# Transformer decoder layer: rotary self-attention, context mixing, sign-weight linear with clipping

A Trainium2 kernel in raw Bass, and a series of changes to it. Each change is traced through the code, then its result is given.

The kernel first transposes the projection weights and keeps them as pairs of fp16 halves whose sum carries the value. `project` then takes 8 blocks of 512 tokens: the Vector engine normalises into `xh`, the Tensor engine transposes and multiplies, and the Scalar engine copies PSUM into the four slots of `raw`. The Pool engine forms the four rotary products in `prod`, the Vector engine combines them, and the results are split into fp16 halves in `pair` and stored to DRAM. `attend` and `tail` follow with softmax attention, the output projection, the context stage and the clipped linear stage. Each engine runs its own instruction stream, and counting semaphores such as `raw_ok`, `prod_ok`, `phi` and `plo` order every hand-over between them.

## The inputs

The reference program's inputs, by name, type and shape:

~~~text
x: float32 [2, 2048, 512]
ctx_1024: float32 [2, 77, 512]
L0_attn_W_q: float32 [512, 512]
L0_attn_W_k: float32 [512, 512]
L0_attn_W_v: float32 [512, 512]
L0_attn_W_o: float32 [512, 512]
L0_ffn_weights: float32 [512, 512]
L0_ffn_scale: float32 [512]
L0_ffn_bias: float32 [512]
~~~

## The kernel

This version passes the check below. Parts that the changes do not touch are left out, as marked.

~~~python
from contextlib import ExitStack
import numpy as np
import concourse.bass as bass
from concourse import mybir
F32 = mybir.dt.float32
F16 = mybir.dt.float16
ALU = mybir.AluOpType
ACT = mybir.ActivationFunctionType
AX_X = mybir.AxisListType.X
P = 128
B, S, D = 2, 2048, 512
H = 16
DK = D // H
T = 77
NTOK = B * S
CH = D // P
BLK = 512
TB = BLK // P
NBLK = NTOK // BLK
WS = 64.0
EPS = 1e-5
CLIP = 100.0
SM_SCALE = 1.0 / float(np.sqrt(np.float32(DK)))
KT = S // P
UQ = 1024
NU = B * H * S // UQ
NSTEP = NU * KT
SR = 3 * DK
MR = SR
AHEAD = 22
NP = 8
POOL_TILES = (0, 1, 3, 4, 6, 7, 9, 10, 12, 13)
TBLK = 256
def after(eng, sem, count):
    if isinstance(count, int) and count <= 0:
        return
    eng.wait_ge(sem, count)
def apart(eng, passed, *waits):
    for sem, c in waits:
        after(eng, sem, c)
    eng.sem_inc(passed)
def decoder_layer(nc, x, ctx_in, wq, wk, wv, wo, wf, fscale, fbias, ident_in, cos_in, sin_in, out):
    r_scr = nc.dram_tensor("r_scr", (2, UQ), F32, kind="Internal").ap()
    q_scr = nc.dram_tensor("q_scr", (B, 2, D, S), F16, kind="Internal").ap()
    k_scr = nc.dram_tensor("k_scr", (B, 2, D, S), F16, kind="Internal").ap()
    att_scr = nc.dram_tensor("att_scr", (B, D, S), F32, kind="Internal").ap()
# ... lines 47 to 49 left out
    with ExitStack() as top:
        def sb(name, shape, dt, st=top):
            return st.enter_context(nc.sbuf_tensor(name, shape, dt))
        def sem(name, st=top):
            return st.enter_context(nc.semaphore(name))
        ps = top.enter_context(nc.psum_tensor("ps", [P, 8, 512], F32))
# ... lines 56 to 75 left out
def weights(nc, sb, sem, ps, wT, ident, cos, sin, xin, tab_in, x_in, wq, wk, wv, x_t, ident_in, cos_in, sin_in):
    with ExitStack() as st:
# ... lines 78 to 83 left out
        NB = 8
        mats = ("wq", "wk", "wv")
        jobs = [(m, c) for m in range(3) for c in range(CH)]
        def dst(j, half):
            m, c = jobs[j]
            return in_order(m, wT[mats[m]][:, half, c, :], "p (e r) -> p e r")
        def src(j):
            return in_order(jobs[j][0], ps[:, j % NB, :], "p (r e) -> p e r")
        def in_order(m, a, pattern):
            return a.rearrange(pattern, e=2) if m < 2 else a
        with nc.Block() as block:
            @block.sync
            def _(sp):
                sp.dma_start(ident[:, :], ident_in).then_inc(id_in, 16)
                for i, w in enumerate((wq, wk, wv)):
                    sp.dma_start(wraw[:, i, :, :], w.rearrange("(o p) i -> p o i", p=P)).then_inc(w_in[i], 16)
                for b in range(B):
                    sp.dma_start(xin[:, b, :, :], x_t[b, 0]).then_inc(x_in[b], 16)
                sp.dma_start(cos[:, :], cos_in).then_inc(tab_in, 16)
                sp.dma_start(sin[:, :], sin_in).then_inc(tab_in, 16)
            @block.tensor
            def _(pe):
                pe.wait_ge(id_in, 16)
                for j, (m, c) in enumerate(jobs):
                    if c == 0:
                        pe.wait_ge(w_in[m], 16)
                    if j >= NB:
                        pe.wait_ge(hi_done, j - NB + 1)
                        pe.wait_ge(lo_done, j - NB + 1)
                    for o in range(CH):
                        ins = pe.transpose(ps[:, j % NB, o * P:(o + 1) * P], wraw[:, m, o, c * P:(c + 1) * P], ident[:, :])
                    ins.then_inc(turned, 1)
            @block.scalar
            def _(act):
                for j in range(len(jobs)):
                    act.wait_ge(turned, j + 1)
                    act.activation(dst(j, 0), src(j), ACT.Copy, scale=WS).then_inc(hi_done, 1)
            @block.vector
            def _(dve):
                for j in range(len(jobs)):
                    dve.wait_ge(hi_done, j + 1)
                    dve.scalar_tensor_tensor(dst(j, 1), src(j), WS, dst(j, 0), ALU.mult, ALU.subtract).then_inc(lo_done, 1)
class late_weights:
    def __init__(self, sb, sem, ps, wT, wfT, ctxT, ctxr, ident, fsc, fbi, ctx_in, wo, wf, fscale, fbias, st):
# ... lines 128 to 142 left out
    def bank(self, j):
        return self.bank0 + j % self.nbank
    def dst(self, j, half):
# ... lines 146 to 150 left out
        return self.ctxT[:, c, half, :, :]
    def src(self, j):
        bank = self.ps[:, self.bank(j), :]
        return bank.rearrange("p (c t) -> p c t", c=CH)[:, :, 0:T] if self.jobs[j][0] == "ctx" else bank
# ... lines 155 to 160 left out
    def turn(self, pe):
        ps, ident = self.ps, self.ident
        for j, (m, c) in enumerate(self.jobs):
            if j == 0:
                pe.wait_ge(self.w_in[0], 16)
            elif m == "ctx":
                pe.wait_ge(self.c_in, 16)
            elif m == "wf":
                pe.wait_ge(self.signed, 1)
            if j >= self.nbank:
                pe.wait_ge(self.hi_done, j - self.nbank + 1)
                pe.wait_ge(self.lo_done, min(j - self.nbank, CH + B - 1) + 1)
            for o in range(CH):
                if m == "ctx":
                    ins = pe.transpose(ps[:, self.bank(j), o * P:o * P + T], self.craw[:, c, o * P:(o + 1) * P], ident[0:T, 0:T])
                else:
                    ins = pe.transpose(ps[:, self.bank(j), o * P:(o + 1) * P], self.wraw[:, 0 if m == "wo" else 1, o, c * P:(c + 1) * P],
                                       ident[:, :])
            ins.then_inc(self.turned, 1)
    def high(self, act):
        for j, (m, _) in enumerate(self.jobs):
            act.wait_ge(self.turned, j + 1)
            act.activation(self.dst(j, 0), self.src(j), ACT.Copy, scale=1.0 if m == "wf" else WS).then_inc(self.hi_done, 1)
    def early(self, act, dve):
        if act is not None:
            act.wait_ge(self.c_in, 16)
            for b in range(B):
                act.activation(self.ctxr[:, b, 0, :], self.craw[:, b, :], ACT.Copy, scale=WS).then_inc(self.c_hi, 1)
        if dve is not None:
            dve.wait_ge(self.w_in[1], 16)
            dve.tensor_scalar(self.wraw[:, 1, :, :], self.wraw[:, 1, :, :], 0.0, 0.5, ALU.is_ge, ALU.subtract).then_inc(self.signed, 1)
            for b in range(B):
                dve.wait_ge(self.c_hi, b + 1)
                dve.scalar_tensor_tensor(self.ctxr[:, b, 1, :], self.craw[:, b, :], WS, self.ctxr[:, b, 0, :], ALU.mult, ALU.subtract)
            dve.wait_ge(self.sc_in, 32)
            dve.tensor_scalar(self.fsc[:, :], self.fsc[:, :], 2.0, None, ALU.mult)
    def low(self, dve):
        for j, (m, _) in enumerate(self.jobs):
            if m != "wf":
                dve.wait_ge(self.hi_done, j + 1)
                dve.scalar_tensor_tensor(self.dst(j, 1), self.src(j), WS, self.dst(j, 0), ALU.mult, ALU.subtract).then_inc(self.lo_done, 1)
def project(nc, sb, sem, ps, wT, ident, v_all, cos, sin, xin, tab_in, x_in, x_t, q_scr, k_scr):
    NT = 2 * CH
    with ExitStack() as st:
        xh = sb("xh", [P, TB, D], F32, st)
        xT = sb("xT", [P, 2, 2, CH, BLK], F16, st)
        stat = sb("stat", [P, TB, 6], F32, st)
        mv = sb("mv", [P, TB, 2], F32, st)
        var = sb("var", [P, TB], F32, st)
        std = sb("std", [P, TB], F32, st)
        rstd = sb("rstd", [P, TB], F32, st)
        raw = sb("raw", [P, 4, BLK], F32, st)
        prod = sb("prod", [P, 4, BLK], F32, st)
        pair = sb("pair", [P, 2, 2, BLK], F16, st)
        stats = sem("stats", st)
        aggr = sem("aggr", st)
        var_ok = sem("var_ok", st)
        std_ok = sem("std_ok", st)
        rstd_ok = sem("rstd_ok", st)
        normed = sem("normed", st)
        turned = sem("turned1", st)
        xhi = sem("xhi", st)
        xlo = sem("xlo", st)
        proj = sem("proj", st)
        raw_ok = sem("raw_ok", st)
        prod_ok = sem("prod_ok", st)
        ro_ok = sem("ro_ok", st)
        phi = sem("phi", st)
        plo = sem("plo", st)
        stored = [sem(f"stored{i}", st) for i in range(2)]
        vps = sem("vps", st)
        v_ok = sem("v_ok", st)
        dve_passed = sem("dve_passed", st)
        pool_passed = sem("pool_passed", st)
        def columns(o):
            return o // CH, (o % 2) * (D // 2) + (o % CH) // 2 * P
        def loop(eng, body):
            for b in range(B):
                body(0, b)
            with eng.Fori(1, NBLK // 2) as i:
                for b in range(B):
                    body(i, b)
        with nc.Block() as block:
            @block.sync
            def _(sp):
                def body(i, b):
                    n = 2 * i + b
                    for o in range(NT):
                        g = NT * n + o
                        m, c0 = columns(o)
                        scr = (q_scr, k_scr)[m]
                        for half, ok in ((0, phi), (1, plo)):
                            sp.wait_ge(ok, g + 1)
                            sp.dma_start(scr[b, half, c0:c0 + P, bass.ds(i * BLK, BLK)],
                                         pair[:, o % 2, half, :]).then_inc(stored[o % 2], 16)
                def load(i, b):
                    n = 2 * i + b
                    sp.wait_ge(normed, TB * (n - 1))
                    sp.dma_start(xin[:, b, :, :], x_t[b, i]).then_inc(x_in[b], 16)
                with sp.Fori(0, NBLK // 2 - 1) as i:
                    for b in range(B):
                        load(i + 1, b)
                        body(i, b)
                for b in range(B):
                    body(NBLK // 2 - 1, b)
                for o in range(2):
                    sp.wait_ge(stored[o], 16 * NT * NBLK)
            @block.vector
            def _(dve):
                def norm(i, b):
                    n = 2 * i + b
                    dve.wait_ge(x_in[b], 16 * (i + 1))
                    for t in range(TB):
                        dve.bn_stats(stat[:, t, :], xin[:, b, t, :]).then_inc(stats, 1)
                    apart(dve, dve_passed, (stats, TB * (n + 1)))
                    for t in range(TB):
                        dve.bn_aggr(mv[:, t, :], stat[:, t, :]).then_inc(aggr, 1)
                    dve.wait_ge(aggr, TB * (n + 1))
                    dve.tensor_scalar(var[:, :], mv[:, :, 1], EPS, None, ALU.add).then_inc(var_ok, 1)
                    dve.wait_ge(std_ok, n + 1)
                    dve.reciprocal(rstd[:, :], std[:, :]).then_inc(rstd_ok, 1)
                    dve.wait_ge(rstd_ok, n + 1)
                    after(dve, turned, CH * n)
                    for t in range(TB):
                        dve.tensor_scalar(xh[:, t, :], xin[:, b, t, :], mv[:, t, 0:1], rstd[:, t:t + 1],
                                          ALU.subtract, ALU.mult).then_inc(normed, 1)
                def low(i, b):
                    n = 2 * i + b
                    for c in range(CH):
                        dve.wait_ge(xhi, CH * n + c + 1)
                        dve.tensor_tensor(xT[:, b, 1, c, :], ps[:, c % 2, :], xT[:, b, 0, c, :], ALU.subtract).then_inc(xlo, 1)
                def rope(i, b):
                    n = 2 * i + b
                    for o in range(NT + 1):
                        if o < NT:
                            g = NT * n + o
                            e = o % 2
                            dve.wait_ge(prod_ok, 2 * g + 2)
                            dve.tensor_tensor(prod[:, 2 * e, :], prod[:, 2 * e, :], prod[:, 2 * e + 1, :],
                                              ALU.add if e else ALU.subtract).then_inc(ro_ok, 1)
                        if o >= 1:
                            g = NT * n + o - 1
                            dve.wait_ge(phi, g + 1)
                            dve.tensor_tensor(pair[:, (o - 1) % 2, 1, :], prod[:, 2 * ((o - 1) % 2), :], pair[:, (o - 1) % 2, 0, :],
                                              ALU.subtract).then_inc(plo, 1)
                norm(0, 0)
                low(0, 0)
                norm(0, 1)
                low(0, 1)
                rope(0, 0)
                with dve.Fori(1, NBLK // 2) as i:
                    norm(i, 0)
                    low(i, 0)
                    rope(i - 1, 1)
                    norm(i, 1)
                    low(i, 1)
                    rope(i, 0)
                rope(NBLK // 2 - 1, 1)
            @block.tensor
            def _(pe):
                def turn(i, b):
                    n = 2 * i + b
                    pe.wait_ge(normed, TB * (n + 1))
                    for c in range(CH):
                        g = CH * n + c
                        after(pe, xhi, g - 1)
                        after(pe, xlo, g - 1)
                        for t in range(TB):
                            ins = pe.transpose(ps[:, c % 2, t * P:(t + 1) * P], xh[:, t, c * P:(c + 1) * P], ident[:, :])
                        ins.then_inc(turned, 1)
                def three(dst, lhs, rhs):
                    k = 0
                    for c in range(CH):
                        for a, r in ((0, 0), (0, 1), (1, 0)):
                            ins = pe.matmul(dst, lhs(a, c), rhs(r, c), start=(k == 0), stop=(k == 3 * CH - 1))
                            k += 1
                    return ins
                def multiply(i, b):
                    n = 2 * i + b
                    pe.wait_ge(xlo, CH * (n + 1))
                    for o in range(NT):
                        g = NT * n + o
                        m, c0 = columns(o)
                        w = wT[("wq", "wk")[m]]
                        after(pe, raw_ok, g - 1)
                        three(ps[:, 2 + o % 2, :], lambda a, c: w[:, a, c, c0:c0 + P],
                              lambda r, c: xT[:, b, r, c, :]).then_inc(proj, 1)
                    for t in range(TB):
                        g = TB * n + t
                        after(pe, v_ok, g - 1)
                        three(ps[:, 6 + t % 2, :], lambda a, c: xT[:, b, a, c, t * P:(t + 1) * P],
                              lambda r, c: wT["wv"][:, r, c, :]).then_inc(vps, 1)
                turn(0, 0)
                turn(0, 1)
                multiply(0, 0)
                with pe.Fori(1, NBLK // 2) as i:
                    turn(i, 0)
                    multiply(i - 1, 1)
                    turn(i, 1)
                    multiply(i, 0)
                multiply(NBLK // 2 - 1, 1)
            @block.scalar
            def _(act):
                def high(i, b):
                    n = 2 * i + b
                    act.wait_ge(var_ok, n + 1)
                    act.activation(std[:, :], var[:, :], ACT.Sqrt).then_inc(std_ok, 1)
                    after(act, vps, TB * (n - 1))
                    for c in range(CH):
                        act.wait_ge(turned, CH * n + c + 1)
                        act.activation(xT[:, b, 0, c, :], ps[:, c % 2, :], ACT.Copy).then_inc(xhi, 1)
                def split(g, o):
                    act.wait_ge(ro_ok, g + 1)
                    if not (isinstance(g, int) and g < 2):
                        act.wait_ge(stored[o % 2], 16 * (g - o % 2))
                    act.activation(pair[:, o % 2, 0, :], prod[:, 2 * (o % 2), :], ACT.Copy).then_inc(phi, 1)
                def evacuate(i, b):
                    n = 2 * i + b
                    for o in range(NT):
                        g = NT * n + o
                        act.wait_ge(proj, g + 1)
                        after(act, prod_ok, 4 * (NT // 2 * n + o // 2 - 1))
                        act.activation(raw[:, o % 4, :], ps[:, 2 + o % 2, :], ACT.Copy, scale=1.0 / WS).then_inc(raw_ok, 1)
                        if o >= 2:
                            split(g - 2, o - 2)
                    for t in range(TB):
                        act.wait_ge(vps, TB * n + t + 1)
                        act.activation(v_all[:, b * H:(b + 1) * H, i * TB + t, :],
                                       ps[:, 6 + t % 2, :].rearrange("p (h d) -> p h d", h=H), ACT.Copy, scale=1.0 / WS).then_inc(v_ok, 1)
                        if t < 2:
                            split(NT * (n + 1) - 2 + t, NT - 2 + t)
                high(0, 0)
                high(0, 1)
                evacuate(0, 0)
                with act.Fori(1, NBLK // 2) as i:
                    high(i, 0)
                    evacuate(i - 1, 1)
                    high(i, 1)
                    evacuate(i, 0)
                evacuate(NBLK // 2 - 1, 1)
            @block.gpsimd
            def _(pool):
                pool.wait_ge(tab_in, 32)
                def body(i, b):
                    n = 2 * i + b
                    for o in range(0, NT, 2):
                        g = NT * n + o
                        even, odd = raw[:, o % 4, :], raw[:, o % 4 + 1, :]
                        table = {t: a[:, bass.ds(i * BLK, BLK)] for t, a in (("cos", cos), ("sin", sin))}
                        for k, (src, t) in enumerate(((even, "cos"), (odd, "sin"), (odd, "cos"), (even, "sin"))):
                            if k == 0:
                                pool_waits = [(raw_ok, g + 2)]
                            if k % 2 == 0:
                                pool_waits += [(phi, g + k // 2 - 1), (plo, g + k // 2 - 1)]
                            else:
                                pool_waits = []
                            if pool_waits:
                                apart(pool, pool_passed, *pool_waits)
                            pool_waits = []
                            pool.tensor_tensor(prod[:, k, :], src, table[t], ALU.mult).then_inc(prod_ok, 1)
                loop(pool, body)
def attend(nc, sb, sem, ps, ident, v_all, q_scr, k_scr, r_scr, att_scr, late):
    UH = S // UQ
    QT = UQ // P
    KB = S // 512
    HS = UH * KT
    QB = UQ // 4
    NPA = len(POOL_TILES) - 1
    ITER = 2 * HS
    NHEAD = B * H
    UNITS = ITER // KT
    with ExitStack() as st:
        late.buffers(st)
        qs = sb("qs", [MR + 1, 2, S], F16, st)
        ks = sb("ks", [MR + 1, 2, S], F16, st)
        vh = sb("vh", [P, 2, KT, DK], F32, st)
        ones = sb("ones", [P, DK], F32, st)
        psum_p = sb("psum_p", [P, 2, UQ], F32, st)
        pr = sb("pr", [P, NP, UQ], F32, st)
        rmax = sb("rmax", [P, QT, KB], F32, st)
        m8 = sb("m8", [P, QT], F32, st)
        mrow = sb("mrow", [QT, P], F16, st)
        od = sb("od", [P, 2, 2 * QB], F32, st)
        d8 = sb("d8", [P, UQ // P], F32, st)
# ... lines 445 to 469 left out
        SC, MX, OV, MISC = 0, 4, 6, 7
        def head_of(s):
            return (s // HS) % 2
# ... lines 473 to 485 left out
        with nc.Block() as block:
            @block.gpsimd
            def _(pool):
                pool.memset(ones[:, :], 1.0).then_inc(init, 1)
                pool.wait_ge(init, 1)
                pool.memset(ks[MR:MR + 1, :, :], 1.0).then_inc(init, 1)
                pool.wait_ge(init, 2)
                def step(it, s):
                    k, u = s % KT, UNITS * it + s // KT
                    if k in POOL_TILES[1:]:
                        n = POOL_TILES.index(k)
                        pool.wait_ge(ex, ITER * it + s + 1)
                        acc = psum_p[:, (s // KT) % 2, :]
                        if n == 1:
                            after(pool, rs_all, u - 1)
                            first = pr[:, (s - k + POOL_TILES[0]) % NP, :]
                        else:
                            after(pool, ps_p, NPA * u + n - 1)
                            first = acc
                        pool.tensor_tensor(acc, first, pr[:, s % NP, :], ALU.add).then_inc(ps_p, 1)
                sweep(pool, step)
            @block.sync
            def _(sp):
                def load(b, i, par):
                    EH = DK // 2
# ... lines 511 to 543 left out
                late.load(sp)
                def heads(b, i, last):
                    base = H // 2 * b + i
                    nb, ni = (b + 1, 0) if isinstance(i, int) and i + 1 == H // 2 else (b, i + 1)
# ... lines 548 to 567 left out
            def _(pe):
                pe.wait_ge(init, 2)
                def maxima(it, s):
# ... lines 571 to 574 left out
                    if s % HS == 0:
                        pe.wait_ge(qk_in[par], 192 * (it + 1 + (0 if s < ITER else 1)))
                    for j in range(2):
                        idx = 2 * k + j
# ... lines 579 to 581 left out
                        pe.matmul(ps[:, MX + j, :], qs[0:SR, par, q0:q0 + P], ks[0:SR, par, kb * 512:(kb + 1) * 512],
                                  start=True, stop=True).then_inc(mx, 1)
                def turn_max(it, s):
                    if s % KT != 1:
# ... lines 586 to 645 left out
            def _(act):
                def evacuate(u, p):
                    act.wait_ge(rs_all, u)
                    after(act, on_ok, u - 2)
                    act.activation(od[:, p, :], ps[:, OV, :], ACT.Copy).then_inc(od_ok, 1)
                def copy(it, par):
                    apart(act, passed, (pv, HS * (2 * it + par - 1)))
                    act.activation(vh[:, par, :, :], v_all[:, 2 * it + par, :, :], ACT.Copy).then_inc(v_copied, 1)
                def step(it, s):
                    g = ITER * it + s
                    act.wait_ge(sc, g + 1)
                    after(act, pv, g - NP + 1)
                    if (s - NP) % KT in POOL_TILES:
                        after(act, ps_p, adds(POOL_TILES, it, s - NP))
                    act.activation(pr[:, s % NP, :], ps[:, SC + 2 * (s % 2):SC + 2 * (s % 2) + 2, :].rearrange("p a n -> p (a n)"),
                                   ACT.Exp, scale=SM_SCALE).then_inc(ex, 1)
                    if s % KT == 0 and not (isinstance(it, int) and g == 0):
                        evacuate(UNITS * it + s // KT, (s // KT - 1) % 2)
                    if s % HS == 11:
                        if s < HS:
                            copy(it, 1)
                        elif not (isinstance(it, int) and it == NHEAD // 2 - 1):
                            copy(it + 1, 0)
                copy(0, 0)
                late.early(act, None)
                sweep(act, step)
                evacuate(NU, 1)
                late.high(act)
            @block.vector
            def _(dve):
                def maxima(it, s):
                    if not exists(it, s):
                        return
                    a = ITER * it + s
                    u = 4 * it + s // KT
                    if s % KT == 0:
                        after(dve, m_all, u)
                    for j in range(2):
                        idx = 2 * (s % KT) + j
                        dve.wait_ge(mx, 2 * a + j + 1)
                        dve.tensor_reduce(rmax[:, idx // KB, idx % KB:idx % KB + 1], ps[:, MX + j, :], AX_X, ALU.max).then_inc(md, 1)
                    if s % KT == KT - 1:
                        dve.wait_ge(md, 2 * a + 2)
                        after(dve, m_t, u)
                        dve.tensor_reduce(m8[:, :], rmax[:, :, :], AX_X, ALU.max).then_inc(m_all, 1)
                def negate(it, s):
                    if s % KT != 2:
                        return
                    v = 4 * it + s // KT
                    if isinstance(v, int) and (v == 0 or v > NU):
                        return
                    dve.wait_ge(m_t, v)
                    q = s // KT - 2
                    if q >= 0:
                        dve.wait_ge(m_in[q // UH], 16 * (UH * it + q % UH + 1))
                    dve.tensor_scalar(mrow[:, :], ps[0:QT, MISC, 0:P], -1.0, None, ALU.mult).then_inc(m_r, 1)
                def invert(it, w):
                    u = UNITS * it + w + 1
                    dve.wait_ge(d8_in, 16 * u)
                    after(dve, r8_out, 16 * (u - 1))
                    dve.reciprocal(r8[:, :], d8[:, :]).then_inc(r8_ok, 1)
                def normalise(it, w):
                    u = UNITS * it + w + 1
                    dve.wait_ge(rb_in, 64 * u)
                    after(dve, at_out, 64 * (u - 1))
                    dve.tensor_tensor(on[:, :], od[:, w % 2, 0:QB], rb[:, :], ALU.mult).then_inc(on_ok, 1)
                def step(it, s):
                    maxima(it, s + AHEAD)
                    negate(it, s + AHEAD)
                    for at, do in ((5, invert), (9, normalise)):
                        if s % KT == at:
                            if s >= KT:
                                do(it, s // KT - 1)
                            elif not (isinstance(it, int) and it == 0):
                                do(it - 1, UNITS - 1)
                for s in range(AHEAD):
                    maxima(0, s)
                    negate(0, s)
                late.early(None, dve)
                sweep(dve, step)
                invert(NHEAD // 2 - 1, 3)
                late.low(dve)
                normalise(NHEAD // 2 - 1, 3)
def tail(nc, sb, sem, ps, wT, wfT, ctxT, ctxr, ident, fsc, fbi, x_s, att_scr, out_s):
    TT = TBLK // P
    NB = NTOK // TBLK
    G = 4
    HC = CH // 2
    with ExitStack() as st:
# ... lines 735 to 768 left out
        A_BANK, C_BANK, D_BANK, H_BANK = 6, 4, 4, 0
        T_BANK = {"D": 0, "B": 2}
        SPLITS = ((0, 0), (1, 0), (0, 1))
# ... lines 772 to 788 left out
        with nc.Block() as block:
            @block.sync
            def _(sp):
                def load_attention(sl, off):
                    if blk := sl.block(off):
                        m, b, i, _ = blk
                        after(sp, a_hi, m - 1)
                        after(sp, a_lo, m - 1)
                        sp.dma_start(aT[:, b, :, :], att_scr[b].rearrange("(c p) s -> p c s", p=P)[:, :, bass.ds(i * TBLK, TBLK)])\
                            .then_inc(a_in[b], 16)
                def load_x(sl, off):
                    if blk := sl.block(off):
                        m, b, i, _ = blk
                        after(sp, taken["A"], TT * (m - 1))
                        sp.dma_start(xin[:, b, :, :], x_s[b, i]).then_inc(x_in[b], 16)
                def store(sl):
                    if blk := sl.block(3):
                        m, b, i, _ = blk
                        sp.wait_ge(final, TT * (m + 1))
                        sp.dma_start(out_s[b, i], y[:, b, :, :]).then_inc(o_out[b], 16)
                def body(sl):
                    load_attention(sl, -2)
                    load_x(sl, -2)
                    store(sl)
                for r in range(2):
                    load_attention(Slot(0, r), 0)
                    load_x(Slot(0, r), 0)
                slots(sp, body)
                for b in range(2):
                    sp.wait_ge(o_out[b], 16 * NB // 2)
            @block.tensor
            def _(pe):
                def turn(g, sl, off, src, k):
                    if not (blk := sl.block(off)):
                        return
                    m = blk[0]
                    pe.wait_ge(normed[k], TT * (m + 1))
                    if g == "D":
                        pe.wait_ge(g_ok, min(m + 2, NB) if isinstance(m, int) else m + 2)
                    after(pe, t_lo[g], HC * m)
                    for c in range(CH):
                        for t in range(TT):
                            o = (c % 2) * TBLK + t * P
                            ins = pe.transpose(ps[:, T_BANK[g] + c // 2, o:o + P], src[:, t, c * P:(c + 1) * P], ident[:, :])
                        if c % 2:
                            ins.then_inc(turned[g], 1)
                def tiles(g, bank, m, terms):
                    for t in range(TT):
                        pairs = terms(t)
                        for k, (lhs, rhs) in enumerate(pairs):
                            ins = pe.matmul(ps[:, bank + t, :], lhs, rhs, start=(k == 0), stop=(k == len(pairs) - 1))
                        ins.then_inc(tile[g], 1)
                def body(sl):
                    turn("D", sl, 3, xh2, 1)
                    turn("B", sl, 1, xh1, 0)
                    if blk := sl.block(2):
                        m, b = blk[:2]
                        pe.wait_ge(g_lo, m + 1)
                        after(pe, taken["D"], TT * (m - 1))
                        tiles("C", C_BANK, m, lambda t: [(gT[:, a, t * P:(t + 1) * P], ctxr[:, b, r, :]) for a, r in SPLITS])
                    if blk := sl.block(0):
                        m, b = blk[:2]
                        pe.wait_ge(a_lo, m + 1)
                        after(pe, taken["A"], TT * m)
                        tiles("A", A_BANK, m, lambda t: [(aP[:, b, a, c, t * P:(t + 1) * P], wT["wo"][:, r, c, :])
                                                         for c in range(CH) for a, r in SPLITS])
                    if blk := sl.block(3):
                        m = blk[0]
                        pe.wait_ge(t_lo["D"], HC * (m + 1))
                        pe.wait_ge(taken["C"], TT * min(m + 2, NB) if isinstance(m, int) else TT * (m + 2))
                        tiles("D", D_BANK, m, lambda t: [(xT2[:, a, c, t * P:(t + 1) * P], wfT[:, c, :])
                                                         for c in range(CH) for a in (0, 1)])
                    if blk := sl.block(1):
                        m, b = blk[:2]
                        pe.wait_ge(t_lo["B"], HC * (m + 1))
                        after(pe, t_lo["D"], HC * (m - 1))
                        after(pe, g_ok, m)
                        n = 0
                        for c in range(CH):
                            for a, r in SPLITS:
                                ins = pe.matmul(ps[0:T, H_BANK, 0:TBLK], ctxT[:, b, a, c, :], xT1[:, r, c, :],
                                                start=(n == 0), stop=(n == 3 * CH - 1))
                                n += 1
                        ins.then_inc(h_ok, 1)
                slots(pe, body)
            @block.scalar
            def _(act):
                def attention(sl, off):
                    if not (blk := sl.block(off)):
                        return
                    m, b, i, _ = blk
                    act.wait_ge(a_in[b], 16 * (i + 1))
                    after(act, tile["A"], TT * (m - 1))
                    act.activation(aP[:, b, 0, :, :], aT[:, b, :, :], ACT.Copy).then_inc(a_hi, 1)
                def high(g, sl, off, dst):
                    if not (blk := sl.block(off)):
                        return
                    for c in range(HC):
                        act.wait_ge(turned[g], HC * blk[0] + c + 1)
                        act.activation(dst[:, 0, 2 * c:2 * c + 2, :], ps[:, T_BANK[g] + c, :].rearrange("p (a t) -> p a t", a=2),
                                       ACT.Copy).then_inc(t_hi[g], 1)
                def root(k, sl, off):
                    if not (blk := sl.block(off)):
                        return
                    act.wait_ge(var_ok[k], blk[0] + 1)
                    act.activation(std[:, k, :], var[:, k, :], ACT.Sqrt).then_inc(std_ok[k], 1)
                def body(sl):
                    high("D", sl, 3, xT2)
                    high("B", sl, 1, xT1)
                    root(1, sl, 2)
                    attention(sl, -1)
                    root(0, sl, 0)
                    if blk := sl.block(1):
                        m = blk[0]
                        act.wait_ge(h_ok, m + 1)
                        after(act, g_lo, m)
                        act.activation(gf[:, :], ps[0:T, H_BANK, 0:TBLK], ACT.Gelu_apprx_tanh, scale=1.0 / WS).then_inc(g_ok, 1)
                        act.wait_ge(g_ok, m + 1)
                        act.activation(gT[:, 0, :], gf[:, :], ACT.Copy).then_inc(g_hi, 1)
                attention(Slot(0, 0), 0)
                slots(act, body)
            @block.vector
            def _(dve):
                def low(g, sl, off, dst):
                    if not (blk := sl.block(off)):
                        return
                    for c in range(HC):
                        dve.wait_ge(t_hi[g], HC * blk[0] + c + 1)
                        dve.tensor_tensor(dst[:, 1, 2 * c:2 * c + 2, :], ps[:, T_BANK[g] + c, :].rearrange("p (a t) -> p a t", a=2),
                                          dst[:, 0, 2 * c:2 * c + 2, :], ALU.subtract).then_inc(t_lo[g], 1)
                def norm(k, g, m, ring, dst, turned_g):
                    dve.wait_ge(taken[g], TT * (m + 1))
                    for t in range(TT):
                        dve.bn_stats(stat[:, k, t, :], xr[:, ring, t, :]).then_inc(stats[k], 1)
                    apart(dve, dve_passed, (stats[k], TT * (m + 1)), (normed[k], TT * m))
                    for t in range(TT):
                        dve.bn_aggr(mv[:, k, t, :], stat[:, k, t, :]).then_inc(aggr[k], 1)
                    dve.wait_ge(aggr[k], TT * (m + 1))
                    dve.tensor_scalar(var[:, k, :], mv[:, k, :, 1], EPS, None, ALU.add).then_inc(var_ok[k], 1)
                    dve.wait_ge(std_ok[k], m + 1)
                    dve.reciprocal(rstd[:, k, :], std[:, k, :]).then_inc(rstd_ok[k], 1)
                    dve.wait_ge(rstd_ok[k], m + 1)
                    after(dve, turned[turned_g], HC * m)
                    for t in range(TT):
                        dve.tensor_scalar(dst[:, t, :], xr[:, ring, t, :], mv[:, k, t, 0:1], rstd[:, k, t:t + 1],
                                          ALU.subtract, ALU.mult).then_inc(normed[k], 1)
                def body(sl):
                    low("D", sl, 3, xT2)
                    low("B", sl, 1, xT1)
                    if blk := sl.block(2):
                        m, b, i, ring = blk
                        for t in range(TT):
                            dve.wait_ge(tile["C"], TT * m + t + 1)
                            dve.scalar_tensor_tensor(xr[:, ring, t, :], ps[:, C_BANK + t, :], 1.0 / WS, xr[:, ring, t, :],
                                                     ALU.mult, ALU.add).then_inc(taken["C"], 1)
                        norm(1, "C", m, ring, xh2, "D")
                    if blk := sl.block(0):
                        m, b, i, ring = blk
                        dve.wait_ge(x_in[b], 16 * (i + 1))
                        after(dve, final, TT * (m - G + 1))
                        for t in range(TT):
                            dve.wait_ge(tile["A"], TT * m + t + 1)
                            dve.scalar_tensor_tensor(xr[:, ring, t, :], ps[:, A_BANK + t, :], 1.0 / WS, xin[:, b, t, :],
                                                     ALU.mult, ALU.add).then_inc(taken["A"], 1)
                        norm(0, "A", m, ring, xh1, "B")
                    if blk := sl.block(3):
                        m, b, i, _ = blk
                        after(dve, o_out[b], 16 * i)
                        for t in range(TT):
                            dve.wait_ge(tile["D"], TT * m + t + 1)
                            dve.tensor_tensor(y[:, b, t, :], ps[:, D_BANK + t, :], fsc[:, :], ALU.mult).then_inc(taken["D"], 1)
                    if blk := sl.block(1):
                        dve.wait_ge(g_hi, blk[0] + 1)
                        dve.tensor_tensor(gT[:, 1, :], gf[:, :], gT[:, 0, :], ALU.subtract).then_inc(g_lo, 1)
                slots(dve, body)
            @block.gpsimd
            def _(pool):
                def attention(sl, off):
                    if not (blk := sl.block(off)):
                        return
                    m, b = blk[:2]
                    pool.wait_ge(a_hi, m + 1)
                    pool.tensor_tensor(aP[:, b, 1, :, :], aT[:, b, :, :], aP[:, b, 0, :, :], ALU.subtract).then_inc(a_lo, 1)
                def body(sl):
                    attention(sl, -1)
                    if blk := sl.block(3):
                        m, b, i, ring = blk
                        for t in range(TT):
                            n = TT * m + t
                            pool.wait_ge(taken["D"], n + 1)
                            pool.tensor_tensor(y[:, b, t, :], y[:, b, t, :], fbi[:, :], ALU.add).then_inc(biased, 1)
                            apart(pool, pool_passed, (biased, n + 1))
                            pool.tensor_scalar(y[:, b, t, :], y[:, b, t, :], CLIP, -CLIP, ALU.min, ALU.max).then_inc(clipped, 1)
                            pool.wait_ge(clipped, n + 1)
                            pool.tensor_tensor(y[:, b, t, :], y[:, b, t, :], xr[:, ring, t, :], ALU.add).then_inc(final, 1)
                attention(Slot(0, 0), 0)
                slots(pool, body)
_INS = ["x", "ctx_1024", "L0_attn_W_q", "L0_attn_W_k", "L0_attn_W_v", "L0_attn_W_o",
# ... lines 987 to 993 left out
def kernel(**inputs):
# ... lines 995 to 998 left out
    for name in _INS:
        a = np.ascontiguousarray(inputs[name])
        arrays[f"in_{name}"] = a
        args.append(nc.dram_tensor(f"in_{name}", a.shape, mybir.dt.from_np(a.dtype), kind="ExternalInput").ap())
    for name, a in _constants().items():
        arrays[f"const_{name}"] = a
        args.append(nc.dram_tensor(f"const_{name}", a.shape, mybir.dt.from_np(a.dtype), kind="ExternalInput").ap())
    args.append(nc.dram_tensor("out_0", (B, S, D), F32, kind="ExternalOutput").ap())
# ... lines 1007 to 1010 left out
~~~

## The check

Each version is built for the chip and then run in the instruction-level simulator with its race detector on. The run must end, and the outputs must be finite and agree with the reference within bounds. A version can fail by a data race (a PSUM bank conflict among them), a semaphore race, a deadlock, NaN or inf, wrong values, a read of memory that it has not written, or a refusal by the build. The simulator fills memory that was never written with NaN and refuses most reads of bytes that still belong to an earlier tile.

## Change 1, to the kernel above

~~~diff
--- before.py
+++ after.py
@@ -210,7 +210,8 @@
         std = sb("std", [P, TB], F32, st)
         rstd = sb("rstd", [P, TB], F32, st)
         raw = sb("raw", [P, 4, BLK], F32, st)
-        prod = sb("prod", [P, 4, BLK], F32, st)
+        prod = sb("prod", [P, 2, 4, BLK], F32, st)
+        EC, OS, OC, ES = range(4)
         pair = sb("pair", [P, 2, 2, BLK], F16, st)
         stats = sem("stats", st)
         aggr = sem("aggr", st)
@@ -223,6 +224,7 @@
         xlo = sem("xlo", st)
         proj = sem("proj", st)
         raw_ok = sem("raw_ok", st)
+        ec_ok = sem("ec_ok", st)
         prod_ok = sem("prod_ok", st)
         ro_ok = sem("ro_ok", st)
         phi = sem("phi", st)
@@ -267,6 +269,7 @@
                     sp.wait_ge(stored[o], 16 * NT * NBLK)
             @block.vector
             def _(dve):
+                dve.wait_ge(tab_in, 32)
                 def norm(i, b):
                     n = 2 * i + b
                     dve.wait_ge(x_in[b], 16 * (i + 1))
@@ -291,17 +294,27 @@
                         dve.tensor_tensor(xT[:, b, 1, c, :], ps[:, c % 2, :], xT[:, b, 0, c, :], ALU.subtract).then_inc(xlo, 1)
                 def rope(i, b):
                     n = 2 * i + b
-                    for o in range(NT + 1):
-                        if o < NT:
-                            g = NT * n + o
-                            e = o % 2
-                            dve.wait_ge(prod_ok, 2 * g + 2)
-                            dve.tensor_tensor(prod[:, 2 * e, :], prod[:, 2 * e, :], prod[:, 2 * e + 1, :],
+                    for o in range(NT + 3):
+                        if o % 2 == 0 and o < NT:
+                            g, q = NT * n + o, NT // 2 * n + o // 2
+                            dve.wait_ge(raw_ok, g + 1)
+                            after(dve, phi, g - 3)
+                            after(dve, plo, g - 3)
+                            dve.tensor_tensor(prod[:, o // 2 % 2, EC, :], raw[:, o % 4, :], cos[:, bass.ds(i * BLK, BLK)],
+                                              ALU.mult).then_inc(ec_ok, 1)
+                        if 2 <= o < NT + 2:
+                            r = o - 2
+                            q, e = NT // 2 * n + r // 2, r % 2
+                            into, other = ((EC, OS), (OC, ES))[e]
+                            if not e:
+                                dve.wait_ge(ec_ok, q + 1)
+                            dve.wait_ge(prod_ok, 3 * q + 2 + e)
+                            dve.tensor_tensor(prod[:, r // 2 % 2, into, :], prod[:, r // 2 % 2, into, :], prod[:, r // 2 % 2, other, :],
                                               ALU.add if e else ALU.subtract).then_inc(ro_ok, 1)
-                        if o >= 1:
-                            g = NT * n + o - 1
-                            dve.wait_ge(phi, g + 1)
-                            dve.tensor_tensor(pair[:, (o - 1) % 2, 1, :], prod[:, 2 * ((o - 1) % 2), :], pair[:, (o - 1) % 2, 0, :],
+                        if o >= 3:
+                            r = o - 3
+                            dve.wait_ge(phi, NT * n + r + 1)
+                            dve.tensor_tensor(pair[:, r % 2, 1, :], prod[:, r // 2 % 2, (EC, OC)[r % 2], :], pair[:, r % 2, 0, :],
                                               ALU.subtract).then_inc(plo, 1)
                 norm(0, 0)
                 low(0, 0)
@@ -373,13 +386,14 @@
                     act.wait_ge(ro_ok, g + 1)
                     if not (isinstance(g, int) and g < 2):
                         act.wait_ge(stored[o % 2], 16 * (g - o % 2))
-                    act.activation(pair[:, o % 2, 0, :], prod[:, 2 * (o % 2), :], ACT.Copy).then_inc(phi, 1)
+                    act.activation(pair[:, o % 2, 0, :], prod[:, o // 2 % 2, (EC, OC)[o % 2], :], ACT.Copy).then_inc(phi, 1)
                 def evacuate(i, b):
                     n = 2 * i + b
                     for o in range(NT):
                         g = NT * n + o
                         act.wait_ge(proj, g + 1)
-                        after(act, prod_ok, 4 * (NT // 2 * n + o // 2 - 1))
+                        after(act, prod_ok, 3 * (NT // 2 * n + o // 2 - 1))
+                        after(act, ec_ok, NT // 2 * n + o // 2 - 1)
                         act.activation(raw[:, o % 4, :], ps[:, 2 + o % 2, :], ACT.Copy, scale=1.0 / WS).then_inc(raw_ok, 1)
                         if o >= 2:
                             split(g - 2, o - 2)
@@ -404,20 +418,13 @@
                 def body(i, b):
                     n = 2 * i + b
                     for o in range(0, NT, 2):
-                        g = NT * n + o
+                        g, q = NT * n + o, NT // 2 * n + o // 2
                         even, odd = raw[:, o % 4, :], raw[:, o % 4 + 1, :]
-                        table = {t: a[:, bass.ds(i * BLK, BLK)] for t, a in (("cos", cos), ("sin", sin))}
-                        for k, (src, t) in enumerate(((even, "cos"), (odd, "sin"), (odd, "cos"), (even, "sin"))):
-                            if k == 0:
-                                pool_waits = [(raw_ok, g + 2)]
-                            if k % 2 == 0:
-                                pool_waits += [(phi, g + k // 2 - 1), (plo, g + k // 2 - 1)]
-                            else:
-                                pool_waits = []
-                            if pool_waits:
-                                apart(pool, pool_passed, *pool_waits)
-                            pool_waits = []
-                            pool.tensor_tensor(prod[:, k, :], src, table[t], ALU.mult).then_inc(prod_ok, 1)
+                        apart(pool, pool_passed, (raw_ok, g + 1), (ro_ok, g - 2))
+                        pool.tensor_tensor(prod[:, o // 2 % 2, ES, :], even, sin[:, bass.ds(i * BLK, BLK)], ALU.mult).then_inc(prod_ok, 1)
+                        apart(pool, pool_passed, (raw_ok, g + 2), (phi, g - 2), (plo, g - 2))
+                        pool.tensor_tensor(prod[:, o // 2 % 2, OS, :], odd, sin[:, bass.ds(i * BLK, BLK)], ALU.mult).then_inc(prod_ok, 1)
+                        pool.tensor_tensor(prod[:, o // 2 % 2, OC, :], odd, cos[:, bass.ds(i * BLK, BLK)], ALU.mult).then_inc(prod_ok, 1)
                 loop(pool, body)
 def attend(nc, sb, sem, ps, ident, v_all, q_scr, k_scr, r_scr, att_scr, late):
     UH = S // UQ
~~~

This moves the even-times-cosine product of the rotary step from the Pool engine to the Vector engine, counts it on a new semaphore ec_ok, and gives prod two slots, used by alternate tile pairs. Two things are to be checked: whether every reader of a prod slot has finished before EC, OS, OC or ES is rewritten, and whether both engines have read raw before evacuate overwrites it.

Slot `o // 2 % 2` of `prod` serves pair q = 4n + o/2 and before it pair q-2, whose tiles are g-4 and g-3. EC of that pair is read by the `ro_ok` subtraction, by `split` and by the `plo` subtraction; its rewrite follows `after(dve, phi, g - 3)` and `after(dve, plo, g - 3)`, which count tile g-4, and `split` had itself waited for `ro_ok`. ES follows `(ro_ok, g - 2)`, which covers tile g-3's reader of ES and tile g-4's reader of OS. OC follows `(phi, g - 2), (plo, g - 2)`, its last readers. Every slot is free when rewritten.

Tile g overwrites the `raw` slot of tile g-4. Three Pool products and one Vector product read each pair. `evacuate` waits for 3(q-1) on `prod_ok` and q-1 on `ec_ok`, exactly the totals of pairs 0 to q-2. The Trainium skill's GPSIMD page has each core take instructions in turn and completion need all eight, so the counts arrive in order.

The Vector engine's new read of `cos` follows `dve.wait_ge(tab_in, 32)`, the sum of two 16-count table DMAs.

Verdict: it passes the check.

Result: the version passed the check.

## Change 2, to the kernel above

~~~diff
--- before.py
+++ after.py
@@ -267,23 +267,33 @@
                     sp.wait_ge(stored[o], 16 * NT * NBLK)
             @block.vector
             def _(dve):
-                def norm(i, b):
-                    n = 2 * i + b
+                dve.wait_ge(tab_in, 32)
+                def statistics(i, b, t):
                     dve.wait_ge(x_in[b], 16 * (i + 1))
-                    for t in range(TB):
-                        dve.bn_stats(stat[:, t, :], xin[:, b, t, :]).then_inc(stats, 1)
+                    dve.bn_stats(stat[:, t, :], xin[:, b, t, :]).then_inc(stats, 1)
+                def variance(i, b):
+                    n = 2 * i + b
                     apart(dve, dve_passed, (stats, TB * (n + 1)))
                     for t in range(TB):
                         dve.bn_aggr(mv[:, t, :], stat[:, t, :]).then_inc(aggr, 1)
                     dve.wait_ge(aggr, TB * (n + 1))
                     dve.tensor_scalar(var[:, :], mv[:, :, 1], EPS, None, ALU.add).then_inc(var_ok, 1)
+                def inverse(i, b):
+                    n = 2 * i + b
                     dve.wait_ge(std_ok, n + 1)
                     dve.reciprocal(rstd[:, :], std[:, :]).then_inc(rstd_ok, 1)
+                def normalise(i, b, t):
+                    n = 2 * i + b
                     dve.wait_ge(rstd_ok, n + 1)
                     after(dve, turned, CH * n)
-                    for t in range(TB):
-                        dve.tensor_scalar(xh[:, t, :], xin[:, b, t, :], mv[:, t, 0:1], rstd[:, t:t + 1],
-                                          ALU.subtract, ALU.mult).then_inc(normed, 1)
+                    dve.tensor_scalar(xh[:, t, :], xin[:, b, t, :], mv[:, t, 0:1], rstd[:, t:t + 1],
+                                      ALU.subtract, ALU.mult).then_inc(normed, 1)
+                norm_steps = [[lambda i, b, t=t: statistics(i, b, t)] for t in range(TB)] + [[variance], [], [inverse]] \
+                    + [[lambda i, b, t=t: normalise(i, b, t)] for t in range(TB)]
+                def norm(i, b):
+                    for steps in norm_steps:
+                        for do in steps:
+                            do(i, b)
                 def low(i, b):
                     n = 2 * i + b
                     for c in range(CH):
~~~

This breaks the Vector engine's norm in project into statistics, variance, inverse and normalise, run in turn from the list norm_steps, and adds an opening wait on tab_in. Two things are to be checked: whether norm_steps issues the same operations as before with the right t and counts of stats, aggr and normed, and whether tab_in reaches 32 without needing Vector engine work that follows the wait.

`norm_steps` has 4 entries of `statistics`, then `[variance]`, `[]`, `[inverse]`, then 4 entries of `normalise`. `norm` walks all 11 in order and calls each with `(i, b)`. The default argument `t=t` fixes t at 0, 1, 2, 3 when each lambda is made. One block therefore issues four `bn_stats`, four `bn_aggr`, one `tensor_scalar` into `var`, one `reciprocal` and four writes of `xh`: `stats`, `aggr` and `normed` each rise by 4, which is what `TB * (n + 1)` counts. The waits on `x_in[b]`, `rstd_ok` and `turned` are now issued once per t with the same value, and a wait that asks again for a count that the same engine has already waited for adds nothing. The operations and their guards are those of the kernel above.

`tab_in` is raised only by the `cos` and `sin` transfers in `weights`, 16 each. They sit on the sync engine, whose body there contains no wait at all, so no Vector instruction is needed for them to finish. Their sum is exactly 32, and `project`'s Pool engine opens with that wait too. The new wait is always met.

Verdict: it passes the check.

Result: the version passed the check.

## Change 3, on top of change 1

~~~diff
--- before.py
+++ after.py
@@ -392,8 +392,7 @@
                     for o in range(NT):
                         g = NT * n + o
                         act.wait_ge(proj, g + 1)
-                        after(act, prod_ok, 3 * (NT // 2 * n + o // 2 - 1))
-                        after(act, ec_ok, NT // 2 * n + o // 2 - 1)
+                        after(act, prod_ok, 4 * (NT // 2 * n + o // 2 - 1))
                         act.activation(raw[:, o % 4, :], ps[:, 2 + o % 2, :], ACT.Copy, scale=1.0 / WS).then_inc(raw_ok, 1)
                         if o >= 2:
                             split(g - 2, o - 2)
~~~

In evacuate, this replaces the two waits ahead of the write to raw, on prod_ok and ec_ok, with one wait on prod_ok at four counts per tile pair. Two things are to be checked: whether the Vector engine's read of raw for EC is finished before that slot is overwritten, and whether prod_ok can reach each count waited for from the tile pairs whose raw is already written.

The Vector engine reads the even slot of `raw` for EC of pair q-2, and tile g = 2q rewrites that slot. One iteration or more earlier the Scalar engine ran `split` for tile g-3, behind `act.wait_ge(ro_ok, g + 1)` taken at that tile. The subtraction for tile g-4 precedes it on the Vector engine and itself waits for `ec_ok` at q-1. So the EC read is complete before the overwrite even without the removed wait.

In the version it starts from, the Pool engine makes three products per pair, ES, OS and OC, each adding 1 to `prod_ok`. Ahead of pair q the Scalar engine has written `raw` for pairs 0 to q-1 only, so `prod_ok` can reach 3q. The new line asks for 4(q-1). At q = 4 that is 12 of 12. At q = 5, block n = 1 with o = 2, it is 16 of 15. The Pool engine's next product, ES of pair 5, needs 11 on `raw_ok`, which stands at 10 because tile 10 is the write being held. Scalar waits for Pool and Pool waits for Scalar: the circle is closed.

Verdict: it deadlocks.

Result: the version deadlocked.

~~~text
DeadlockException: Deadlock detected!
simulate(): machine quiescent with 30 timeline(s) still parked — deadlock:
  core 0 I-12070: parked on SemWait { wait: SyncWait { sync_type: semaphore, id: 124, ant_name: Some("phi"), wait_mode: sem_ge_reg, wait_value: None, wait_reg: Some("SP_tmp_307") }, receive_overhead_ns: 0 }
  core 0 I-1255: parked on DeviceAcquire { device: Engine { engine: PE, component: WAIT_STAGE }, role: OTHER, parts: DeviceParts { mask: 65535, mode: 0 } }
  core 0 I-1255: parked on SemWait { wait: SyncWait { sync_type: semaphore, id: 120, ant_name: Some("raw_ok"), wait_mode: sem_ge_reg, wait_value: None, wait_reg: Some("PE_tmp_1252") }, receive_overhead_ns: 29 }
  core 0 I-1256: parked on DeviceAcquire { device: Engine { engine: PE, component: WAIT_STAGE }, role: OTHER, parts: DeviceParts { mask: 65535, mode: 0 } }
[cut]
~~~

## Change 4, on top of change 1

~~~diff
--- before.py
+++ after.py
@@ -270,29 +270,38 @@
             @block.vector
             def _(dve):
                 dve.wait_ge(tab_in, 32)
-                def norm(i, b):
-                    n = 2 * i + b
+                def statistics(i, b, t):
                     dve.wait_ge(x_in[b], 16 * (i + 1))
-                    for t in range(TB):
-                        dve.bn_stats(stat[:, t, :], xin[:, b, t, :]).then_inc(stats, 1)
+                    dve.bn_stats(stat[:, t, :], xin[:, b, t, :]).then_inc(stats, 1)
+                def variance(i, b):
+                    n = 2 * i + b
                     apart(dve, dve_passed, (stats, TB * (n + 1)))
                     for t in range(TB):
                         dve.bn_aggr(mv[:, t, :], stat[:, t, :]).then_inc(aggr, 1)
                     dve.wait_ge(aggr, TB * (n + 1))
                     dve.tensor_scalar(var[:, :], mv[:, :, 1], EPS, None, ALU.add).then_inc(var_ok, 1)
+                def inverse(i, b):
+                    n = 2 * i + b
                     dve.wait_ge(std_ok, n + 1)
                     dve.reciprocal(rstd[:, :], std[:, :]).then_inc(rstd_ok, 1)
+                def normalise(i, b, t):
+                    n = 2 * i + b
                     dve.wait_ge(rstd_ok, n + 1)
                     after(dve, turned, CH * n)
-                    for t in range(TB):
-                        dve.tensor_scalar(xh[:, t, :], xin[:, b, t, :], mv[:, t, 0:1], rstd[:, t:t + 1],
-                                          ALU.subtract, ALU.mult).then_inc(normed, 1)
+                    dve.tensor_scalar(xh[:, t, :], xin[:, b, t, :], mv[:, t, 0:1], rstd[:, t:t + 1],
+                                      ALU.subtract, ALU.mult).then_inc(normed, 1)
+                norm_steps = [[lambda i, b, t=t: statistics(i, b, t)] for t in range(TB)] + [[variance], [], [inverse]] \
+                    + [[lambda i, b, t=t: normalise(i, b, t)] for t in range(TB)]
+                def norm(i, b):
+                    for steps in norm_steps:
+                        for do in steps:
+                            do(i, b)
                 def low(i, b):
                     n = 2 * i + b
                     for c in range(CH):
                         dve.wait_ge(xhi, CH * n + c + 1)
                         dve.tensor_tensor(xT[:, b, 1, c, :], ps[:, c % 2, :], xT[:, b, 0, c, :], ALU.subtract).then_inc(xlo, 1)
-                def rope(i, b):
+                def rope(i, b, following):
                     n = 2 * i + b
                     for o in range(NT + 3):
                         if o % 2 == 0 and o < NT:
@@ -316,19 +325,23 @@
                             dve.wait_ge(phi, NT * n + r + 1)
                             dve.tensor_tensor(pair[:, r % 2, 1, :], prod[:, r // 2 % 2, (EC, OC)[r % 2], :], pair[:, r % 2, 0, :],
                                               ALU.subtract).then_inc(plo, 1)
+                        if following:
+                            for do in norm_steps[o]:
+                                do(*following)
                 norm(0, 0)
                 low(0, 0)
                 norm(0, 1)
                 low(0, 1)
-                rope(0, 0)
-                with dve.Fori(1, NBLK // 2) as i:
-                    norm(i, 0)
+                rope(0, 0, (1, 0))
+                def two(i, last):
                     low(i, 0)
-                    rope(i - 1, 1)
-                    norm(i, 1)
+                    rope(i - 1, 1, (i, 1))
                     low(i, 1)
-                    rope(i, 0)
-                rope(NBLK // 2 - 1, 1)
+                    rope(i, 0, None if last else (i + 1, 0))
+                with dve.Fori(1, NBLK // 2 - 1) as i:
+                    two(i, False)
+                two(NBLK // 2 - 1, True)
+                rope(NBLK // 2 - 1, 1, None)
             @block.tensor
             def _(pe):
                 def turn(i, b):
@@ -374,10 +387,12 @@
                 multiply(NBLK // 2 - 1, 1)
             @block.scalar
             def _(act):
-                def high(i, b):
+                def root(i, b):
                     n = 2 * i + b
                     act.wait_ge(var_ok, n + 1)
                     act.activation(std[:, :], var[:, :], ACT.Sqrt).then_inc(std_ok, 1)
+                def high(i, b):
+                    n = 2 * i + b
                     after(act, vps, TB * (n - 1))
                     for c in range(CH):
                         act.wait_ge(turned, CH * n + c + 1)
@@ -387,7 +402,7 @@
                     if not (isinstance(g, int) and g < 2):
                         act.wait_ge(stored[o % 2], 16 * (g - o % 2))
                     act.activation(pair[:, o % 2, 0, :], prod[:, o // 2 % 2, (EC, OC)[o % 2], :], ACT.Copy).then_inc(phi, 1)
-                def evacuate(i, b):
+                def evacuate(i, b, following):
                     n = 2 * i + b
                     for o in range(NT):
                         g = NT * n + o
@@ -403,15 +418,20 @@
                                        ps[:, 6 + t % 2, :].rearrange("p (h d) -> p h d", h=H), ACT.Copy, scale=1.0 / WS).then_inc(v_ok, 1)
                         if t < 2:
                             split(NT * (n + 1) - 2 + t, NT - 2 + t)
+                root(0, 0)
                 high(0, 0)
+                root(0, 1)
                 high(0, 1)
-                evacuate(0, 0)
-                with act.Fori(1, NBLK // 2) as i:
+                evacuate(0, 0, (1, 0))
+                def two(i, last):
                     high(i, 0)
-                    evacuate(i - 1, 1)
+                    evacuate(i - 1, 1, (i, 1))
                     high(i, 1)
-                    evacuate(i, 0)
-                evacuate(NBLK // 2 - 1, 1)
+                    evacuate(i, 0, None if last else (i + 1, 0))
+                with act.Fori(1, NBLK // 2 - 1) as i:
+                    two(i, False)
+                two(NBLK // 2 - 1, True)
+                evacuate(NBLK // 2 - 1, 1, None)
             @block.gpsimd
             def _(pool):
                 pool.wait_ge(tab_in, 32)
~~~

This spreads the next block's norm_steps through the Vector engine's rope, splits root from high on the Scalar engine, passes following to rope and evacuate, and peels the last loop iteration. Two things are to be checked: whether normalise overwrites xh only after the previous block's transposes have read it, and whether a root is issued for every block so that std_ok reaches the count inverse awaits.

`normalise` for block n waits for `CH * n` on `turned`. Each block's `turn` adds 4, one on the last transpose of each c, and the Trainium skill's TensorE page says matmuls complete in program order. The count 4n therefore means blocks 0 to n-1 have read `xh`. The Tensor engine issues `turn(i, 0)` before `multiply(i - 1, 1)`, so that count does not depend on the rope in progress. The overwrite is safe.

In `project`, `root` is called twice, as `root(0, 0)` and `root(0, 1)`. `evacuate` takes `following`, but no line in it uses the name, so `std_ok` ends at 2. Step 6 of `norm_steps` is `inverse`; in `rope(0, 0, (1, 0))` it belongs to block n = 2 and waits for 3. The Vector engine stops at o = 6, with tiles 0 to 4 combined and `ro_ok` at 5. The Scalar engine writes tile 7 and then enters `split` for tile 5, which needs 6. It never reaches the value copies, so `v_ok` stays 0, and the Tensor engine's third value tile in `multiply(0, 0)` needs 1. All three are stopped.

Verdict: it deadlocks.

Result: the version deadlocked.

~~~text
DeadlockException: Deadlock detected!
simulate(): machine quiescent with 43 timeline(s) still parked — deadlock:
  core 0 I-1337: parked on DeviceAcquire { device: Engine { engine: PE, component: WAIT_STAGE }, role: OTHER, parts: DeviceParts { mask: 65535, mode: 0 } }
  core 0 I-1337: parked on SemWait { wait: SyncWait { sync_type: semaphore, id: 129, ant_name: Some("v_ok"), wait_mode: sem_ge_imm, wait_value: Some(1), wait_reg: None }, receive_overhead_ns: 29 }
  core 0 I-1338: parked on DeviceAcquire { device: Engine { engine: PE, component: WAIT_STAGE }, role: OTHER, parts: DeviceParts { mask: 65535, mode: 0 } }
  core 0 I-1339: parked on DeviceAcquire { device: Engine { engine: PE, component: WAIT_STAGE }, role: OTHER, parts: DeviceParts { mask: 65535, mode: 0 } }
[cut]
~~~
